# Spectral and pointwise convolution, two spline layers, GELU and residual add

A Trainium2 kernel in raw Bass, and a series of changes to it. Each change is traced through the code, then its result is given.

The kernel first computes Fourier modes and group statistics of each image, mixes the modes with complex weights, and writes inverse row data to DRAM. `second_half` then walks 128 tiles of 1024 columns: TensorE forms `y_ps` from the convolution and the row data, and two spline layers follow, each a sum of 15 products accumulated in PSUM. At step i TensorE runs `y` of tile i + 2, layer 0 of tile i + 1 and layer 1 of tile i, while ScalarE and VectorE prepare the features those products read. ScalarE applies GELU into `act_out`, a GpSimd DMA accumulates `x` onto it, and an SP DMA stores it to `out`. Counting semaphores order all of this, and `steps` passes an index `i`, a runtime value in the rolled loop, together with a Python number `like` that decides which waits are emitted.

## The inputs

The reference program's inputs, by name, type and shape:

~~~text
x: float32 [16, 64, 128, 128]
L0_conv_spec_w1_r: float32 [64, 64, 16, 16]
L0_conv_spec_w1_i: float32 [64, 64, 16, 16]
L0_conv_spec_w2_r: float32 [64, 64, 16, 16]
L0_conv_spec_w2_i: float32 [64, 64, 16, 16]
L0_conv_conv_w: float32 [64, 64]
L0_conv_conv_b: float32 [64]
L0_conv_k1_base: float32 [64, 64]
L0_conv_k1_spline: float32 [64, 64, 8]
L0_conv_k1_scaler: float32 [64, 64]
L0_conv_k2_base: float32 [64, 64]
L0_conv_k2_spline: float32 [64, 64, 8]
L0_conv_k2_scaler: float32 [64, 64]
~~~

## The kernel

This version passes the check below. Parts that the changes do not touch are left out, as marked.

~~~python
from contextlib import ExitStack
import numpy as np
import concourse.bass as bass
from concourse import mybir
F32 = mybir.dt.float32
ALU = mybir.AluOpType
ACT = mybir.ActivationFunctionType
AX = mybir.AxisListType
P = 128
B, C, H, W = 16, 64, 128, 128
G = 32
CG = C // G
MODES = 16
EPS = 1e-5
ORDER, GRID = 3, 5
KNOT = 2.0 / GRID
NB = GRID + ORDER
EDGE = (NB + ORDER) * KNOT / 2
KNOTS = [(k + 0.5) * KNOT for k in range(NB // 2 + 1)]
NK = len(KNOTS)
F_SILU, F_X, F_ABS, F_CUBES, F_SQUARE, F_CUBE = 0, 1, 2, 3, 3 + 2 * NK, 4 + 2 * NK
NF = 5 + 2 * NK
NS = MODES + 1
NU = 2 * MODES + 1
CH_GRP = 8
N_GRP = C // CH_GRP
MIX_ROWS = 8
MIX_BUFS = 3
MIX_CHUNKS = 2 * MODES // MIX_ROWS
S_BANK = 8
PAIRS = B // 2
TN = 1024
TH = TN // W
TILES_PAIR = H * W // TN
TILES = PAIRS * TILES_PAIR
MM = 512
RING = 2
HH = TH // 2
# ... lines 39 to 61 left out
def build(nc, x, w1_r, w1_i, w2_r, w2_i, conv_w, conv_b, k1_base, k1_spline, k1_scaler,
          k2_base, k2_spline, k2_scaler, dft_h, dft_w, inv_h, inv_w, pick, ident, out):
    modes_dram = nc.dram_tensor("modes_scratch", [2 * MODES, 2 * B, MODES * C], F32, kind="Internal").ap()
    rows_dram = nc.dram_tensor("rows_scratch", [B, H, 2 * MODES * C], F32, kind="Internal").ap()
    with ExitStack() as keep:
        def held(name, shape):
            return keep.enter_context(nc.sbuf_tensor(name, shape, F32))
# ... lines 69 to 78 left out
        x_loaded = keep.enter_context(nc.semaphore("x_loaded"))
        rows_loaded = keep.enter_context(nc.semaphore("rows_loaded"))
        inverse_rows(nc, locals())
        second_half(nc, locals())
def first_half(nc, t):
    with ExitStack() as ctx:
        def sb(name, shape):
            return ctx.enter_context(nc.sbuf_tensor(name, shape, F32))
# ... lines 87 to 91 left out
        with ExitStack() as inner:
            t["rs_signed"] = inner.enter_context(nc.sbuf_tensor("rs_signed", [P, 2, B], F32))
            t["mix_w"] = [inner.enter_context(nc.sbuf_tensor(f"mix_w{i}", [P, C, MIX_ROWS, MODES], F32))
                          for i in range(MIX_BUFS)]
            t["modes_doubled"] = [inner.enter_context(nc.semaphore(f"modes_doubled{i}")) for i in range(2)]
            t["mix_loaded"] = [inner.enter_context(nc.semaphore(f"mix_loaded{k}")) for k in range(MIX_CHUNKS)]
            statistics(nc, t)
            mix_modes(nc, t)
def load_mix_part(nc, t, k, part, o0, n_o):
    half, rows = k // (MODES // MIX_ROWS), k % (MODES // MIX_ROWS) * MIX_ROWS
    src = ((t["w1_r"], t["w1_i"]), (t["w2_r"], t["w2_i"]))[half][part]
    nc.sync.dma_start(t["mix_w"][k % MIX_BUFS][part * C:(part + 1) * C, bass.ds(o0, n_o)],
                      src[:, bass.ds(o0, n_o), rows:rows + MIX_ROWS, :]).then_inc(t["mix_loaded"][k], 16)
def place(j):
    if isinstance(j, int):
        return j // TILES_PAIR, j % TILES_PAIR, j % RING, j % 2
    return (j >> 4) & (PAIRS - 1), j & (TILES_PAIR - 1), j & (RING - 1), j & 1
def tile_in_dram(a, pair, k):
    v = a.rearrange("(p i) c (t h) w -> p (i c) t (h w)", i=2, h=TH)
    return v[bass.ds(pair, 1), :, bass.ds(k, 1), :].rearrange("p c t n -> (p c) (t n)")
def load_tile(sp, t, where):
    pair, k, slot, par = where
    x_in = t["x"].rearrange("(p i) c (t n h) w -> p t n c i (h w)", i=2, n=2, h=HH)
    rows_in = t["rows_dram"].rearrange("(p i) (t n h) (q o) -> p i t n q h o", i=2, n=2, h=HH, o=C)
    for n in range(2):
        dst = t["x_ring"][n * C:(n + 1) * C, bass.ds(slot, 1), :].rearrange("c a (i m) -> c (a i) m", i=2)
        sp.dma_start(dst, x_in[bass.ds(pair, 1), bass.ds(k, 1), n].rearrange("p t c i m -> (p t c) i m"))\
          .then_inc(t["x_loaded"], 16)
        for i in range(2):
            at = n * C + i * 2 * MODES
            dst = t["rows_t"][at:at + 2 * MODES, bass.ds(par, 1), :, :].rearrange("q a h o -> q (a h) o")
            sp.dma_start(dst, rows_in[bass.ds(pair, 1), i, bass.ds(k, 1), n].rearrange("p t q h o -> (p t q) h o"))\
              .then_inc(t["rows_loaded"], 16)
def prepare_weights(nc, t):
    conv_two, conv_bias, kan_w, inv_w_sb = t["conv_two"], t["conv_bias"], t["kan_w"], t["inv_w_sb"]
    with ExitStack() as ctx:
        def sb(name, shape):
            return ctx.enter_context(nc.sbuf_tensor(name, shape, F32))
        def sem(name):
            return ctx.enter_context(nc.semaphore(name))
        PAD = ORDER + 1
# ... lines 133 to 142 left out
        turned = [ctx.enter_context(nc.psum_tensor(f"turned{i}", [P, C], F32)) for i in range(2)]
# ... lines 144 to 149 left out
        def _(sp):
            loads = [(eye[:], t["ident"])]
            for l, (b_, s_, c_) in enumerate(((t["k1_base"], t["k1_spline"], t["k1_scaler"]),
                                              (t["k2_base"], t["k2_spline"], t["k2_scaler"]))):
                loads += [(spline[l][:], s_), (scaler[l][:], c_), (mats[l][:, F_SILU, 0, :], b_)]
            loads += [(conv_nat[:, d, :], t["conv_w"]) for d in range(2)]
            for dst, src in loads:
                sp.dma_start(dst, src).then_inc(natural_loaded, 16)
            for d in range(2):
                sp.dma_start(conv_bias[d * C:(d + 1) * C, :],
                             t["conv_b"].rearrange("(c a) -> c a", a=1)).then_inc(consts_loaded, 16)
            sp.dma_start(inv_w_sb[:], t["inv_w"]).then_inc(consts_loaded, 16)
            sp.wait_ge(natural_loaded, 16 * len(loads))
            for l in range(2):
                sp.wait_ge(bias_ready, l + 1)
                sp.dma_start(t["kan_b"][l][C:P, :], t["kan_b"][l][0:C, :]).then_inc(consts_loaded, 16)
            sp.wait_ge(consts_loaded, 80)
        n_loads = 1 + 2 * 3 + 2
        @block.vector
        def _(dve):
            links = [0]
            def link(ins):
                links[0] += 1
                ins.then_inc(worked, 1)
                dve.wait_ge(worked, links[0])
# ... lines 175 to 177 left out
            for l in range(2):
# ... lines 179 to 222 left out
                nc.vector.tensor_copy(m[:, F_ABS, :], first)
                nc.vector.tensor_reduce(t["kan_b"][l][0:C, :], zero, AX.X, ALU.add).then_inc(bias_ready, 1)
                link(nc.vector.memset(both[l][:], 0.0))
                nc.vector.tensor_copy(mats[l][:, :, 1, :], mats[l][:, :, 0, :]).then_inc(doubled, 1)
# ... lines 227 to 233 left out
        def _(pe):
            pe.wait_ge(natural_loaded, 16 * n_loads)
            pe.wait_ge(doubled, 2)
            for n, (l, f) in enumerate(jobs):
                src = conv_nat[:] if l is None else mats[l][:, f, :, :]
                if n >= 2:
                    pe.wait_ge(turn_kept, n - 1)
                nc.tensor.matmul(turned[n % 2][:], src.rearrange("o d i -> o (d i)"), eye[:],
                                 start=True, stop=True).then_inc(turn_done, 1)
def forward(nc, t):
    modes, stats = t["modes"], t["stats"]
    with ExitStack() as ctx:
        def sb(name, shape):
            return ctx.enter_context(nc.sbuf_tensor(name, shape, F32))
        def sem(name):
            return ctx.enter_context(nc.semaphore(name))
        PARTS = 8
        QC = C // PARTS
# ... lines 252 to 255 left out
        along_h = [ctx.enter_context(nc.psum_tensor(f"along_h{i}", [P, CH_GRP, NU], F32)) for i in range(4)]
        along_w = [ctx.enter_context(nc.psum_tensor(f"along_w{i}", [C, S_BANK, 2, 2 * MODES], F32)) for i in range(3)]
# ... lines 258 to 265 left out
        def _(sp):
            def load(par, b):
                for q in range(PARTS):
                    src = t["x"][b].rearrange("c h w -> h c w") if isinstance(b, int) else \
                        t["x"][bass.ds(b, 1)].rearrange("a c h w -> h (a c) w")
                    sp.dma_start(img[:, par, q * QC:(q + 1) * QC, :],
                                 src[:, q * QC:(q + 1) * QC, :]).then_inc(img_loaded[par][q], 16)
            sp.dma_start(dft_h_sb[:], t["dft_h"]).then_inc(tables_loaded, 16)
            sp.dma_start(dft_w_sb[:], t["dft_w"]).then_inc(tables_loaded, 16)
            load(0, 0)
            load(1, 1)
            with sp.Fori(1, B // 2) as b2:
                for par in range(2):
                    sp.wait_ge(modes_kept, 2 * b2 + par)
                    load(par, 2 * b2 + par)
        @block.vector
        def _(dve):
            with dve.Fori(0, B // 2) as b2:
                for par in range(2):
                    b = 2 * b2 + par
                    for q in range(PARTS):
                        dve.wait_ge(img_loaded[par][q], 16 * (b2 + 1))
                        for g in range(q * QC // CG, (q + 1) * QC // CG):
                            ins = nc.vector.bn_stats(stats[:, bass.ds(b, 1), g, :],
                                                     img[:, par, CG * g:CG * (g + 1), :].rearrange("p c w -> p (c w)"))
                    dve.wait_ge(along_w_done, b + 1)
                    for i in range(3):
                        n = min(S_BANK, NS - S_BANK * i)
                        ins = nc.vector.tensor_copy(
                            modes[0:C, S_BANK * i:S_BANK * i + n, :, :, bass.ds(b, 1)].rearrange("p s g m b -> p (s g m) b"),
                            along_w[i][:, 0:n, :, :].rearrange("p s g (m b) -> p (s g m) b", b=1))
                    ins.then_inc(modes_kept, 1)
        @block.tensor
        def _(pe):
            pe.sem_inc(modes_kept, 1)
            pe.wait_ge(tables_loaded, 32)
            with pe.Fori(0, B // 2) as b2:
                for par in range(2):
                    b = 2 * b2 + par
                    for g in range(N_GRP):
                        if g % (QC // CH_GRP) == 0:
                            pe.wait_ge(img_loaded[par][g * CH_GRP // QC], 16 * (b2 + 1))
                        pe.wait_ge(freq_ready, N_GRP * b + (g + 1))
                        for c in range(CH_GRP):
                            ins = nc.tensor.matmul(along_h[g % 4][:, c, :], img[:, par, CH_GRP * g + c, :],
                                                   dft_h_sb[:], start=True, stop=True)
                        ins.then_inc(along_h_done, 1)
                    pe.wait_ge(freq_ready, N_GRP * b + (N_GRP + 4))
                    pe.wait_ge(modes_kept, b + 1)
                    for s in range(NS):
                        dst = along_w[s // S_BANK][:, s % S_BANK, :, :].rearrange("p g m -> p (g m)")
                        ins = nc.tensor.matmul(dst, freq[:, par, s, :], dft_w_sb[:, 0, :],
                                               start=True, stop=(s == 0))
                        if s > 0:
                            ins = nc.tensor.matmul(dst, freq[:, par, MODES + s, :], dft_w_sb[:, 1, :],
                                                   start=False, stop=True)
                    ins.then_inc(along_w_done, 1)
        @block.scalar
        def _(act):
            act.sem_inc(freq_ready, 4)
            with act.Fori(0, B // 2) as b2:
                for par in range(2):
                    b = 2 * b2 + par
                    for g in range(N_GRP):
                        act.wait_ge(along_h_done, N_GRP * b + (g + 1))
                        nc.scalar.activation(freq[:, par, :, CH_GRP * g:CH_GRP * (g + 1)],
                                             along_h[g % 4][:].rearrange("p c u -> p u c"),
                                             ACT.Copy).then_inc(freq_ready, 1)
def statistics(nc, t):
    modes, stats = t["modes"], t["stats"]
    conv_two, conv_bias, image_rs, pair_bias = t["conv_two"], t["conv_bias"], t["image_rs"], t["pair_bias"]
    with ExitStack() as ctx:
        def sb(name, shape):
            return ctx.enter_context(nc.sbuf_tensor(name, shape, F32))
        def sem(name):
            return ctx.enter_context(nc.semaphore(name))
# ... lines 342 to 357 left out
        ps_mean = ctx.enter_context(nc.psum_tensor("ps_mean", [P, B, G], F32))
        ps_var = ctx.enter_context(nc.psum_tensor("ps_var", [P, B, G], F32))
        ps_bias = [ctx.enter_context(nc.psum_tensor(f"ps_bias{i}", [P, PAIRS], F32)) for i in range(2)]
# ... lines 361 to 366 left out
        def _(sp):
            sp.dma_start(pick_sb[:], t["pick"]).then_inc(pick_loaded, 16)
            for k, ss in enumerate((slice(0, S_BANK), slice(S_BANK, NS))):
                for part in range(2):
                    src = modes[0:C, ss, :, part * MODES:(part + 1) * MODES, :]
                    dst = modes[C:P, ss, :, (1 - part) * MODES:(2 - part) * MODES, :]
                    sp.dma_start(dst.rearrange("p s g k b -> p (s g) (k b)"),
                                 src.rearrange("p s g k b -> p (s g) (k b)")).then_inc(t["modes_doubled"][k], 16)
                for part in range(2):
                    load_mix_part(nc, t, k, part, 0, C)
        @block.tensor
        def _(pe):
            pe.wait_ge(set_up, 2)
            for eo in range(2):
                ins = nc.tensor.matmul(ps_mean[:], avg[:], stats[:, :, :, 3 * eo + 1], start=(eo == 0), stop=(eo == 1))
            ins.then_inc(mean_done, 1)
            pe.wait_ge(dev_ready, 1)
            for eo in range(2):
                nc.tensor.matmul(ps_var[:], avg_sq[:], stats[:, :, :, 3 * eo + 2], start=(eo == 0), stop=False)
            for eo in range(2):
                ins = nc.tensor.matmul(ps_var[:], avg_sq[:], dev_sq[:, eo], start=False, stop=(eo == 1))
            ins.then_inc(var_done, 1)
            pe.wait_ge(rm_ready, 1)
            for i in range(2):
                rows = slice(i * C, (i + 1) * C)
                ins = nc.tensor.matmul(ps_bias[i][rows, :], conv_two[rows, :], pair_rm[rows, :], start=True, stop=True,
                                       tile_position=(i * C, i * C))
            ins.then_inc(bias_done, 1)
        @block.scalar
        def _(act):
            act.wait_ge(var_ready, 1)
            nc.scalar.activation(root[:], var[:], ACT.Sqrt).then_inc(root_ready, 1)
        @block.vector
        def _(dve):
            links = [0]
            def link(ins):
                links[0] += 1
                ins.then_inc(chain, 1)
                dve.wait_ge(chain, links[0])
# ... lines 406 to 412 left out
            nc.vector.scalar_tensor_tensor(out=dev_sq[:], in0=dev[:], scalar=float(n_half), in1=dev[:],
                                           op0=ALU.mult, op1=ALU.mult).then_inc(dev_ready, 1)
            def pick_own(k, src, dst):
                link(nc.vector.tensor_tensor(picked[:, k], src[:], pick_sb[:].unsqueeze(1).to_broadcast([P, B, G]),
                                             ALU.mult))
                link(nc.vector.tensor_reduce(dst[:], picked[:, k], AX.X, ALU.add))
# ... lines 419 to 450 left out
def mix_modes(nc, t):
    modes, modes_dram, rs_signed = t["modes"], t["modes_dram"], t["rs_signed"]
    with ExitStack() as ctx:
        def sb(name, shape):
            return ctx.enter_context(nc.sbuf_tensor(name, shape, F32))
        def sem(name):
            return ctx.enter_context(nc.semaphore(name))
        normed = [sb(f"normed{i}", [P, MODES + 1, 2, B]) for i in range(2)]
        mixed = [sb(f"mixed{i}", [2 * B, MODES * C]) for i in range(2)]
        ps = [ctx.enter_context(nc.psum_tensor(f"mix_ps{i}", [C, 2, MM], F32)) for i in range(2)]
# ... lines 461 to 464 left out
        CHUNK = MIX_ROWS // 2
        @block.vector
        def _(dve):
            nc.vector.memset(normed[0][:, MODES, :, :], 0.0).then_inc(cleared, 1)
            nc.vector.memset(normed[1][:, MODES, :, :], 0.0).then_inc(cleared, 1)
            for quarter in range(4):
                half, x0 = quarter // 2, quarter % 2 * S_BANK
                if quarter == 1:
                    dve.wait_ge(t["modes_doubled"][1], 32)
                with dve.Fori(0, S_BANK // 2) as x2:
                    for u in range(2):
                        xx = 2 * x2 + (u + x0)
                        s = xx if half == 0 else xx * -1 + MODES
                        dve.wait_ge(mix_done, xx + (MODES * half + 1))
                        nc.vector.tensor_tensor(
                            normed[u][:, 0:MODES, :, :].rearrange("p k r b -> p r k b"),
                            modes[:, bass.ds(s, 1), half, :, :].rearrange("p s (r k) b -> p (s r) k b", r=2),
                            rs_signed[:].unsqueeze(2).to_broadcast([P, 2, MODES, B]),
                            ALU.mult).then_inc(normed_ready, 1)
        @block.tensor
        def _(pe):
            pe.sem_inc(mix_done, 2)
            pe.wait_ge(cleared, 2)
            for k in range(MIX_CHUNKS):
                pe.wait_ge(t["mix_loaded"][k], 32 if k < 2 else 16 * MIX_ROWS)
                with pe.Fori(0, CHUNK) as x2:
                    for u in range(2):
                        row = 2 * x2 + u
                        pe.wait_ge(normed_ready, row + (MIX_ROWS * k + 1))
                        pe.wait_ge(mix_kept, row + (MIX_ROWS * k + 1))
                        for ky in range(MODES):
                            ins = nc.tensor.matmul(
                                ps[u][:, ky // 8, (ky % 8) * C:(ky % 8 + 1) * C],
                                normed[u][:, ky:ky + 2, :, :].rearrange("p k r b -> p (k r b)"),
                                t["mix_w"][k % MIX_BUFS][:, :, bass.ds(row, 1), ky].rearrange("p o x -> p (o x)"),
                                start=True, stop=True)
                        ins.then_inc(mix_done, 1)
        @block.scalar
        def _(act):
            act.sem_inc(mix_kept, 2)
            act.sem_inc(stored[0], 16)
            act.sem_inc(stored[1], 16)
            with act.Fori(0, MODES) as x2:
                for u in range(2):
                    act.wait_ge(mix_done, 2 * x2 + (u + 3))
                    act.wait_ge(stored[u], 16 * (x2 + 1))
                    nc.scalar.activation(mixed[u][:], ps[u][0:2 * B, :, :].rearrange("p a n -> p (a n)"),
                                         ACT.Copy).then_inc(mix_kept, 1)
        @block.sync
        def _(sp):
            for k in range(MIX_CHUNKS):
                if MIX_BUFS <= k + 2 < MIX_CHUNKS:
                    sp.wait_ge(mix_done, MIX_ROWS * k + 2)
                with sp.Fori(0, CHUNK) as x2:
                    for u in range(2):
                        n = 2 * x2 + (u + MIX_ROWS * k)
                        sp.wait_ge(mix_kept, n + 3)
                        sp.dma_start(modes_dram[bass.ds(n, 1)].rearrange("a q f -> (a q) f"),
                                     mixed[u][:]).then_inc(stored[u], 16)
                        if k + 2 < MIX_CHUNKS:
                            load_mix_part(nc, t, k + 2, u, x2 * (C // CHUNK), C // CHUNK)
            for u in range(2):
                sp.wait_ge(stored[u], 16 * (MODES + 1))
def inverse_rows(nc, t):
    modes_dram, rows_dram = t["modes_dram"], t["rows_dram"]
    with ExitStack() as ctx:
        def sb(name, shape):
            return ctx.enter_context(nc.sbuf_tensor(name, shape, F32))
        def sem(name):
            return ctx.enter_context(nc.semaphore(name))
        K = 4 * MODES
        BANKS = 2 * MODES * C // MM
# ... lines 537 to 539 left out
        ps = [[ctx.enter_context(nc.psum_tensor(f"rows_ps{u}{k}", [H, MM], F32)) for k in range(BANKS)]
# ... lines 541 to 549 left out
        def _(sp):
            def load(pair, p):
                for u in range(2):
                    sp.dma_start(spec[p][u * K:(u + 1) * K, :],
                                 src[:, bass.ds(2 * pair + u, 1), :].rearrange("k b f -> k (b f)"))\
                      .then_inc(spec_loaded[p], 16)
            def store(pair, p, u):
                sp.dma_start(rows_dram[bass.ds(2 * pair + u, 1)].rearrange("a h f -> (a h) f"),
                             rows[p][u][:]).then_inc(rows_stored[p][u], 16)
            for u in range(2):
                sp.dma_start(inv_h_sb[u][u * K:(u + 1) * K], t["inv_h"]).then_inc(inv_h_loaded, 16)
            load(0, 0)
            load(1, 1)
            with sp.Fori(0, PAIRS // 2 - 1) as pair2:
                for p in range(2):
                    pair = 2 * pair2 + p
                    for u in range(2):
                        sp.wait_ge(rows_kept[u], BANKS * pair + 2 * BANKS)
                        store(pair, p, u)
                    load(pair + 2, p)
            for u in range(2):
                sp.wait_ge(rows_stored[0][u], 32)
            load_tile(sp, t, place(0))
            for pair in range(PAIRS - 2, PAIRS):
                for u in range(2):
                    sp.wait_ge(rows_kept[u], BANKS * (pair + 2))
                    store(pair, pair % 2, u)
                if pair == PAIRS - 2:
                    sp.wait_ge(t["x_loaded"], 32)
                    sp.wait_ge(t["rows_loaded"], 64)
                    load_tile(sp, t, place(1))
            for p in range(2):
                for u in range(2):
                    sp.wait_ge(rows_stored[p][u], 16 * (PAIRS // 2 + 1))
        @block.tensor
        def _(pe):
            pe.wait_ge(inv_h_loaded, 32)
            pe.wait_ge(inv_h_zero, 2)
            with pe.Fori(0, PAIRS // 2) as pair2:
                for p in range(2):
                    pair = 2 * pair2 + p
                    pe.wait_ge(spec_loaded[p], 32 * (pair2 + 1))
                    for k in range(BANKS):
                        for u in range(2):
                            pe.wait_ge(rows_kept[u], BANKS * pair + (k + 1))
                            part, cols = k // (BANKS // 2), k % (BANKS // 2) * MM
                            nc.tensor.matmul(ps[u][k][:], inv_h_sb[u][:, part, :], spec[p][:, cols:cols + MM],
                                             start=True, stop=True).then_inc(rows_done[u], 1)
        def keep(eng, u, copy):
            eng.sem_inc(rows_kept[u], BANKS)
            for p in range(2):
                eng.sem_inc(rows_stored[p][u], 16)
            with eng.Fori(0, PAIRS // 2) as pair2:
                for p in range(2):
                    eng.wait_ge(rows_stored[p][u], 16 * (pair2 + 1))
                    for k in range(BANKS):
                        eng.wait_ge(rows_done[u], 2 * BANKS * pair2 + (BANKS * p + k + 1))
                        copy(rows[p][u][:, k * MM:(k + 1) * MM], ps[u][k][:]).then_inc(rows_kept[u], 1)
        @block.scalar
        def _(act):
            keep(act, 0, lambda dst, src_: nc.scalar.activation(dst, src_, ACT.Copy))
        @block.vector
        def _(dve):
            for u in range(2):
                other = slice((1 - u) * K, (2 - u) * K)
                nc.vector.memset(inv_h_sb[u][other], 0.0).then_inc(inv_h_zero, 1)
            keep(dve, 1, nc.vector.tensor_copy)
def second_half(nc, t):
    x, out, kan_w, kan_b, conv_two, inv_w_sb, image_rs, pair_bias = (
        t[n] for n in ("x", "out", "kan_w", "kan_b", "conv_two", "inv_w_sb", "image_rs", "pair_bias"))
    x_ring, rows, x_loaded, rows_loaded = (t[n] for n in ("x_ring", "rows_t", "x_loaded", "rows_loaded"))
    with ExitStack() as ctx:
        def sb(name, shape):
            return ctx.enter_context(nc.sbuf_tensor(name, shape, F32))
        def ps(name):
            return ctx.enter_context(nc.psum_tensor(name, [P, TN], F32))
        def sem(name):
            return ctx.enter_context(nc.semaphore(name))
        consts = [sb(f"consts{p}", [P, 1]) for p in range(2)]
        conv_t = [sb(f"conv_t{p}", [P, P]) for p in range(2)]
        X = [sb(f"X{l}", [P, TN]) for l in range(2)]
        S = [sb(f"S{l}", [P, TN]) for l in range(2)]
        clipped = [sb(f"clipped{l}", [P, TN]) for l in range(2)]
        size = [sb(f"size{l}", [P, TN]) for l in range(2)]
        square = [sb(f"square{l}", [P, TN]) for l in range(2)]
        offset = [[sb(f"offset{l}{q}", [P, TN]) for q in range(NK)] for l in range(2)]
        cube = [[sb(f"cube{q}{side}", [P, TN]) for side in "rl"] for q in range(NK)]
        inner_cube = sb("inner_cube", [P, TN])
        act_out = sb("act_out", [P, TN])
        knot = [sb(f"knot{q}", [P, 1]) for q in range(NK)]
        y_ps, l2_ps = ps("y_ps"), ps("l2_ps")
        l1_ps = [ps("l1_ps0"), ps("l1_ps1")]
        out_stored = sem("out_stored")
        consts_ready, conv_ready, knots_ready = sem("consts_ready"), sem("conv_ready"), sem("knots_ready")
        y_done = sem("y_done")
        X_ready = [sem("X0_ready"), sem("X1_ready")]
        S_ready = [sem("S0_ready"), sem("S1_ready")]
        clip_ready = [sem("clip0_ready"), sem("clip1_ready")]
        size_ready = [sem("size0_ready"), sem("size1_ready")]
        offset_ready = [sem("offset0_ready"), sem("offset1_ready")]
        square_ready = [sem("square0_ready"), sem("square1_ready")]
        cube_ready = [sem("cube0_ready"), sem("cube1_ready")]
        used = [sem("used0"), sem("used1")]
        USES = NK + 1
        gelu_ready = sem("gelu_ready")
        x_added = sem("x_added")
        seen, seen_by_sp, seen_by_pool = sem("seen"), sem("seen_by_sp"), sem("seen_by_pool")
        first, last = -1, TILES - 1
        LOOP0, LOOP1 = 2, TILES - 4
        assert (LOOP1 - LOOP0) % 2 == 0
        def steps(eng, body):
            for i in range(first, LOOP0):
                body(i, i)
            with eng.Fori(0, (LOOP1 - LOOP0) // 2) as turn:
                for u in range(2):
                    body(2 * turn + (LOOP0 + u), LOOP0 + u)
            for i in range(LOOP1, last + 1):
                body(i, i)
        def work(i, like):
            return [(0, i + 1, like + 1)] * (like < last) + [(1, i, like)] * (like >= 0)
        def following(i, like, layer):
            if layer == 0 and like >= 0:
                return 1, i, like, False
            if layer == 0:
                return 0, i + 2, like + 2, True
            if like + 2 <= last:
                return 0, i + 2, like + 2, False
            if like + 1 <= last:
                return 1, i + 1, like + 1, True
            return None
        def tile_of(ring, j):
            slot = j % RING if isinstance(j, int) else j & (RING - 1)
            return ring[:, slot, :] if isinstance(slot, int) else ring[:, bass.ds(slot, 1), :].rearrange("p a n -> p (a n)")
        block = ctx.enter_context(nc.Block())
        @block.sync
        def _(sp):
            def store(where):
                sp.dma_start(tile_in_dram(out, *where[:2]), act_out[:]).then_inc(out_stored, 16)
            AHEAD = 4
            for j in range(2, AHEAD):
                sp.wait_ge(y_done, j)
                load_tile(sp, t, place(j))
            with sp.Fori(AHEAD, TILES) as j:
                loaded, stored = place(j), place(j - AHEAD)
                sp.wait_ge(y_done, j)
                sp.sem_inc(seen_by_sp, 1)
                load_tile(sp, t, loaded)
                sp.wait_ge(x_added, 16 * (j - (AHEAD - 1)))
                store(stored)
            for j in range(TILES - AHEAD, TILES):
                sp.wait_ge(x_added, 16 * (j + 1))
                store(place(j))
            sp.wait_ge(out_stored, 16 * TILES)
        @block.gpsimd
        def _(pool):
            with pool.Fori(0, TILES) as j:
                pool.wait_ge(gelu_ready, j + 1)
                pool.sem_inc(seen_by_pool, 1)
                pool.dma_start(act_out[:], tile_in_dram(x, *place(j)[:2]), accum_op=ALU.add).then_inc(x_added, 16)
        @block.vector
        def _(dve):
            def prepare(j, par, like):
                pair = j // TILES_PAIR if isinstance(j, int) else (j >> 4) & (PAIRS - 1)
                if like >= 2:
                    dve.wait_ge(y_done, j - 1)
                    dve.wait_ge(S_ready[0], j - 1)
                nc.vector.tensor_copy(consts[par][:], pair_bias[:, bass.ds(pair, 1)]).then_inc(consts_ready, 1)
                for i in range(2):
                    nc.vector.tensor_scalar(conv_t[par][:, i * C:(i + 1) * C], conv_two[:],
                                            image_rs[:, bass.ds(2 * pair + i, 1)], None, ALU.mult).then_inc(conv_ready, 1)
            def clip(layer, tile, like):
                dve.wait_ge(X_ready[layer], tile + 1)
                if like >= 1:
                    dve.wait_ge(used[layer], USES * tile - (USES - 1))
                    dve.wait_ge(cube_ready[layer], (2 * NK + 1) * tile)
                nc.vector.tensor_scalar(clipped[layer][:], X[layer][:], -EDGE, EDGE,
                                        ALU.max, ALU.min).then_inc(clip_ready[layer], 1)
            def cubes(layer, tile, like, q):
                dve.wait_ge(offset_ready[layer], NK * tile + (q + 1))
                before = (1, tile - 2, like - 2) if layer == 0 else (0, tile + 1, like + 1)
                if like == 1 and layer == 0:
                    before = (0, tile - 1, like - 1)
                if like == last and layer == 1:
                    before = (1, tile - 1, like - 1)
                if before[2] >= 0:
                    dve.wait_ge(used[before[0]], USES * before[1] + (q + 1))
                for side, (a, op) in enumerate(((KNOTS[q], ALU.max), (-KNOTS[q], ALU.min))):
                    nc.vector.scalar_tensor_tensor(out=cube[q][side][:], in0=clipped[layer][:], scalar=a,
                                                   in1=offset[layer][q][:], op0=op,
                                                   op1=ALU.mult).then_inc(cube_ready[layer], 1)
                return before
            def cube_of_x(layer, tile, like, before):
                dve.wait_ge(square_ready[layer], tile + 1)
                if before[2] >= 0:
                    dve.wait_ge(used[before[0]], USES * before[1] + USES)
                nc.vector.tensor_tensor(inner_cube[:], clipped[layer][:], square[layer][:],
                                        ALU.mult).then_inc(cube_ready[layer], 1)
            def step(i, like):
                for layer, tile, like_ in work(i, like):
                    after = following(i, like, layer)
                    for q in range(NK):
                        before = cubes(layer, tile, like_, q)
                        if q == 1 and after and not after[3]:
                            clip(*after[:3])
                        if q == 2 and layer == 0 and like + 3 <= last:
                            prepare(i + 3, (like + 3) % 2, like + 3)
                    cube_of_x(layer, tile, like_, before)
                    if after and after[3]:
                        clip(*after[:3])
            for j in range(2):
                prepare(j, j, j)
            for q in range(NK):
                nc.vector.memset(knot[q][:], -KNOTS[q]).then_inc(knots_ready, 1)
            clip(0, 0, 0)
            steps(dve, step)
        @block.scalar
        def _(act):
            def take(layer, tile, par, like):
                if layer == 0:
                    act.wait_ge(y_done, tile + 1)
                    act.wait_ge(consts_ready, tile + 1)
                    src, bias = y_ps, consts[par][:, 0:1]
                else:
                    act.wait_ge(used[0], USES * tile + USES)
                    src, bias = l1_ps[par], kan_b[0][:, 0:1]
                if like >= 1:
                    act.wait_ge(clip_ready[layer], tile)
                nc.scalar.activation(X[layer][:], src[:], ACT.Identity, bias=bias).then_inc(X_ready[layer], 1)
                if like >= 1:
                    act.wait_ge(used[layer], USES * tile - (USES - 1))
                nc.scalar.activation(S[layer][:], src[:], ACT.Silu, bias=bias).then_inc(S_ready[layer], 1)
            def squares(layer, tile, like):
                act.wait_ge(clip_ready[layer], tile + 1)
                nc.scalar.activation(size[layer][:], clipped[layer][:], ACT.Abs).then_inc(size_ready[layer], 1)
                act.wait_ge(size_ready[layer], tile + 1)
                for q in range(NK):
                    nc.scalar.activation(offset[layer][q][:], size[layer][:], ACT.Square,
                                         bias=knot[q][:, 0:1]).then_inc(offset_ready[layer], 1)
                if like >= 1:
                    act.wait_ge(used[layer], USES * tile)
                nc.scalar.activation(square[layer][:], size[layer][:], ACT.Square).then_inc(square_ready[layer], 1)
            def gelu(j, like):
                act.wait_ge(used[1], USES * j + USES)
                if like >= 1:
                    act.wait_ge(out_stored, 16 * j)
                nc.scalar.activation(act_out[:], l2_ps[:], ACT.Gelu, bias=kan_b[1][:, 0:1]).then_inc(gelu_ready, 1)
            def step(i, like):
                for layer, tile, like_ in work(i, like):
                    after = following(i, like, layer)
                    if after:
                        take(after[0], after[1], after[2] % 2, after[2])
                    if layer == 0 and like >= 1:
                        gelu(i - 1, like - 1)
                    if after:
                        squares(*after[:3])
                if like == last:
                    gelu(last - 1, last - 1)
                    gelu(last, last)
            act.wait_ge(knots_ready, NK)
            take(0, 0, 0, 0)
            squares(0, 0, 0)
            steps(act, step)
        @block.tensor
        def _(pe):
            def y(j, par, like):
                pe.wait_ge(x_loaded, 32 * (j + 1))
                pe.wait_ge(rows_loaded, 64 * (j + 1))
                pe.wait_ge(conv_ready, 2 * (j + 1))
                if not isinstance(j, int) or j > 0:
                    pe.wait_ge(S_ready[0], j)
                pe.sem_inc(seen, 1)
                src = tile_of(x_ring, j)
                for n in range(2):
                    for i in range(2):
                        half, image = slice(n * C, (n + 1) * C), slice(i * C, (i + 1) * C)
                        nc.tensor.matmul(y_ps[image, n * MM:(n + 1) * MM], conv_t[par][half, image],
                                         src[half, i * MM:(i + 1) * MM], start=True, stop=False, skip_group_check=True,
                                         tile_position=(n * C, i * C))
                for h in range(HH):
                    for n in range(2):
                        for i in range(2):
                            half, image = slice(n * C, (n + 1) * C), slice(i * C, (i + 1) * C)
                            at = n * MM + h * W
                            ins = nc.tensor.matmul(y_ps[image, at:at + W], rows[half, par, h, :], inv_w_sb[half, i, :],
                                                   start=False, stop=(h == HH - 1), skip_group_check=True,
                                                   tile_position=(n * C, i * C))
                ins.then_inc(y_done, 1)
            def product(dst, layer, f, src):
                pe.sem_inc(seen, 1)
                for n in range(TN // MM):
                    for r in range(2):
                        rows_, cols = slice(r * C, (r + 1) * C), slice(n * C, (n + 1) * C)
                        ins = nc.tensor.matmul(dst[cols, r * MM:(r + 1) * MM], kan_w[layer][rows_, f, :],
                                               src[rows_, n * MM:(n + 1) * MM], start=(f == 0), stop=(f == NF - 1),
                                               tile_position=(r * C, n * C))
                return ins
            def step(i, like):
                if like + 2 <= last:
                    y(i + 2, like % 2, like)
                for layer, tile, like_ in work(i, like):
                    dst = l1_ps[like_ % 2] if layer == 0 else l2_ps
                    pe.wait_ge(S_ready[layer], tile + 1)
                    if layer == 0 and like_ >= 2:
                        pe.wait_ge(S_ready[1], tile - 1)
                    if layer == 1 and like_ >= 1:
                        pe.wait_ge(gelu_ready, tile)
                    product(dst, layer, F_SILU, S[layer])
                    pe.wait_ge(size_ready[layer], tile + 1)
                    product(dst, layer, F_X, clipped[layer])
                    product(dst, layer, F_ABS, size[layer])
                    for q in range(NK):
                        for side in range(2):
                            pe.wait_ge(cube_ready[layer], (2 * NK + 1) * tile + (2 * q + side + 1))
                            ins = product(dst, layer, F_CUBES + 2 * q + side, cube[q][side])
                        ins.then_inc(used[layer], 1)
                    pe.wait_ge(square_ready[layer], tile + 1)
                    product(dst, layer, F_SQUARE, square[layer])
                    pe.wait_ge(cube_ready[layer], (2 * NK + 1) * tile + (2 * NK + 1))
                    product(dst, layer, F_CUBE, inner_cube).then_inc(used[layer], 1)
            y(0, 0, -2)
            steps(pe, step)
_INS = ["x", "spec_w1_r", "spec_w1_i", "spec_w2_r", "spec_w2_i", "conv_w", "conv_b", "k1_base", "k1_spline",
        "k1_scaler", "k2_base", "k2_spline", "k2_scaler"]
def kernel(**inputs):
    import numpy as _np
    import concourse.bacc as _bacc
    from concourse import mybir as _mybir
    from concourse.bass_utils import run_bass_kernel_spmd as _run
    nc = _bacc.Bacc("TRN2", target_bir_lowering=False, num_devices=1)
    arrays, args = {}, []
    for name in _INS:
        a = _np.ascontiguousarray(inputs[name if name == "x" else f"L0_conv_{name}"])
        arrays[f"in_{name}_dram"] = a
        args.append(nc.dram_tensor(f"in_{name}_dram", a.shape, _mybir.dt.from_np(a.dtype), kind="ExternalInput").ap())
    for name, a in tables().items():
        arrays[f"{name}_dram"] = a
        args.append(nc.dram_tensor(f"{name}_dram", a.shape, _mybir.dt.from_np(a.dtype), kind="ExternalInput").ap())
    out = nc.dram_tensor("out_0_dram", (B, C, H, W), _mybir.dt.float32, kind="ExternalOutput").ap()
    build(nc, *args, out)
    r = _run(nc, [arrays], core_ids=[0])
    return r.results[0]["out_0_dram"]
~~~

## The check

Each version is built for the chip and then run in the instruction-level simulator with its race detector on. The run must end, and the outputs must be finite and agree with the reference within bounds. A version can fail by a data race (a PSUM bank conflict among them), a semaphore race, a deadlock, NaN or inf, wrong values, a read of memory that it has not written, or a refusal by the build. The simulator fills memory that was never written with NaN and refuses most reads of bytes that still belong to an earlier tile.

## Change 1, to the kernel above

~~~diff
--- before.py
+++ after.py
@@ -635,11 +635,11 @@
         offset = [[sb(f"offset{l}{q}", [P, TN]) for q in range(NK)] for l in range(2)]
         cube = [[sb(f"cube{q}{side}", [P, TN]) for side in "rl"] for q in range(NK)]
         inner_cube = sb("inner_cube", [P, TN])
-        act_out = sb("act_out", [P, TN])
+        act_out = sb("act_out", [P, 2, TN])
         knot = [sb(f"knot{q}", [P, 1]) for q in range(NK)]
-        y_ps, l2_ps = ps("y_ps"), ps("l2_ps")
-        l1_ps = [ps("l1_ps0"), ps("l1_ps1")]
-        out_stored = sem("out_stored")
+        y_ps, l1_ps = ps("y_ps"), ps("l1_ps")
+        l2_ps = [ps("l2_ps0"), ps("l2_ps1")]
+        out_stored = [sem("out_stored0"), sem("out_stored1")]
         consts_ready, conv_ready, knots_ready = sem("consts_ready"), sem("conv_ready"), sem("knots_ready")
         y_done = sem("y_done")
         X_ready = [sem("X0_ready"), sem("X1_ready")]
@@ -652,10 +652,10 @@
         used = [sem("used0"), sem("used1")]
         USES = NK + 1
         gelu_ready = sem("gelu_ready")
-        x_added = sem("x_added")
+        x_added = [sem("x_added0"), sem("x_added1")]
         seen, seen_by_sp, seen_by_pool = sem("seen"), sem("seen_by_sp"), sem("seen_by_pool")
         first, last = -1, TILES - 1
-        LOOP0, LOOP1 = 2, TILES - 4
+        LOOP0, LOOP1 = 4, TILES - 4
         assert (LOOP1 - LOOP0) % 2 == 0
         def steps(eng, body):
             for i in range(first, LOOP0):
@@ -683,29 +683,34 @@
         block = ctx.enter_context(nc.Block())
         @block.sync
         def _(sp):
-            def store(where):
-                sp.dma_start(tile_in_dram(out, *where[:2]), act_out[:]).then_inc(out_stored, 16)
+            def store(j, where, par):
+                sp.wait_ge(x_added[par], 8 * (j - par) + 16)
+                sp.dma_start(tile_in_dram(out, *where[:2]), act_out[:, par, :]).then_inc(out_stored[par], 16)
             AHEAD = 4
             for j in range(2, AHEAD):
                 sp.wait_ge(y_done, j)
                 load_tile(sp, t, place(j))
-            with sp.Fori(AHEAD, TILES) as j:
-                loaded, stored = place(j), place(j - AHEAD)
-                sp.wait_ge(y_done, j)
-                sp.sem_inc(seen_by_sp, 1)
-                load_tile(sp, t, loaded)
-                sp.wait_ge(x_added, 16 * (j - (AHEAD - 1)))
-                store(stored)
+            with sp.Fori(AHEAD // 2, TILES // 2) as turn:
+                for par in range(2):
+                    j = 2 * turn + par
+                    loaded, stored = place(j), place(j - AHEAD)
+                    sp.wait_ge(y_done, j)
+                    sp.sem_inc(seen_by_sp, 1)
+                    load_tile(sp, t, loaded)
+                    store(j - AHEAD, stored, par)
             for j in range(TILES - AHEAD, TILES):
-                sp.wait_ge(x_added, 16 * (j + 1))
-                store(place(j))
-            sp.wait_ge(out_stored, 16 * TILES)
+                store(j, place(j), j % 2)
+            for par in range(2):
+                sp.wait_ge(out_stored[par], 8 * TILES)
         @block.gpsimd
         def _(pool):
-            with pool.Fori(0, TILES) as j:
-                pool.wait_ge(gelu_ready, j + 1)
-                pool.sem_inc(seen_by_pool, 1)
-                pool.dma_start(act_out[:], tile_in_dram(x, *place(j)[:2]), accum_op=ALU.add).then_inc(x_added, 16)
+            with pool.Fori(0, TILES // 2) as turn:
+                for par in range(2):
+                    j = 2 * turn + par
+                    pool.wait_ge(gelu_ready, j + 1)
+                    pool.sem_inc(seen_by_pool, 1)
+                    pool.dma_start(act_out[:, par, :], tile_in_dram(x, *place(j)[:2]),
+                                   accum_op=ALU.add).then_inc(x_added[par], 16)
         @block.vector
         def _(dve):
             def prepare(j, par, like):
@@ -771,7 +776,7 @@
                     src, bias = y_ps, consts[par][:, 0:1]
                 else:
                     act.wait_ge(used[0], USES * tile + USES)
-                    src, bias = l1_ps[par], kan_b[0][:, 0:1]
+                    src, bias = l1_ps, kan_b[0][:, 0:1]
                 if like >= 1:
                     act.wait_ge(clip_ready[layer], tile)
                 nc.scalar.activation(X[layer][:], src[:], ACT.Identity, bias=bias).then_inc(X_ready[layer], 1)
@@ -790,15 +795,17 @@
                 nc.scalar.activation(square[layer][:], size[layer][:], ACT.Square).then_inc(square_ready[layer], 1)
             def gelu(j, like):
                 act.wait_ge(used[1], USES * j + USES)
-                if like >= 1:
-                    act.wait_ge(out_stored, 16 * j)
-                nc.scalar.activation(act_out[:], l2_ps[:], ACT.Gelu, bias=kan_b[1][:, 0:1]).then_inc(gelu_ready, 1)
+                if like >= 2:
+                    act.wait_ge(out_stored[like % 2], 8 * (j - like % 2))
+                nc.scalar.activation(act_out[:, like % 2, :], l2_ps[like % 2][:], ACT.Gelu,
+                                     bias=kan_b[1][:, 0:1]).then_inc(gelu_ready, 1)
             def step(i, like):
                 for layer, tile, like_ in work(i, like):
                     after = following(i, like, layer)
                     if after:
                         take(after[0], after[1], after[2] % 2, after[2])
-                    if layer == 0 and like >= 1:
+                    if layer == 0 and like >= 2 and like % 2 == 0:
+                        gelu(i - 2, like - 2)
                         gelu(i - 1, like - 1)
                     if after:
                         squares(*after[:3])
@@ -847,12 +854,12 @@
                 if like + 2 <= last:
                     y(i + 2, like % 2, like)
                 for layer, tile, like_ in work(i, like):
-                    dst = l1_ps[like_ % 2] if layer == 0 else l2_ps
+                    dst = l1_ps if layer == 0 else l2_ps[like_ % 2]
                     pe.wait_ge(S_ready[layer], tile + 1)
-                    if layer == 0 and like_ >= 2:
-                        pe.wait_ge(S_ready[1], tile - 1)
-                    if layer == 1 and like_ >= 1:
-                        pe.wait_ge(gelu_ready, tile)
+                    if layer == 0 and like_ >= 1:
+                        pe.wait_ge(S_ready[1], tile)
+                    if layer == 1 and like_ >= 2:
+                        pe.wait_ge(gelu_ready, tile - 1)
                     product(dst, layer, F_SILU, S[layer])
                     pe.wait_ge(size_ready[layer], tile + 1)
                     product(dst, layer, F_X, clipped[layer])
~~~

The change doubles `act_out` and `l2_ps` by tile parity, makes `l1_ps` single, splits `out_stored` and `x_added` by parity, and issues `gelu` in pairs on even steps. Two things are to be checked: whether the engines' waits on `S_ready[1]`, `gelu_ready` and `used` protect `l1_ps` and `l2_ps` without forming a cycle, and whether each `gelu` overwrites its `act_out` half only after that half's previous store.

PE's layer 0 products write `l1_ps`; `take(1, ...)` reads it, and its second activation increments `S_ready[1]`. Layer 0 of tile t waits `S_ready[1]` at t, so tile t - 1 has been read. At step i that needs `take(1, i)`, which waits `used[0]` at 6i + 6 and `used[1]` at 6i - 5, both produced in PE step i - 1. Layer 1 of tile i waits `gelu_ready` at i - 1, so the GELU of tile i - 2 has read that `l2_ps`. The pair issued before `squares(1, i)` needs at most `used[1]` 6i, again from PE step i - 1. Each of these waits leads back to PE step i - 1 or earlier, so they close no circle.

`gelu` of tile j, parity p, waits `out_stored[p]` at 8(j - p), which is 16 for each of the (j - p)/2 earlier stores of that half. The loop's `like` values are 4 and 5, so its GELUs carry 2 and 3 and emit the wait; 0 and 1 occur only at step 2, for the first writers. `store` of j - 2 needs the GELU of j - 2, which ACT issues earlier, and follows the load of j + 2, where there is one, which needs `y(j + 1)` from PE step j - 1, so the wait can be met.

Verdict: it passes the check.

Result: the version passed the check.

## Change 2, on top of change 1

~~~diff
--- before.py
+++ after.py
@@ -655,7 +655,7 @@
         x_added = [sem("x_added0"), sem("x_added1")]
         seen, seen_by_sp, seen_by_pool = sem("seen"), sem("seen_by_sp"), sem("seen_by_pool")
         first, last = -1, TILES - 1
-        LOOP0, LOOP1 = 4, TILES - 4
+        LOOP0, LOOP1 = 2, TILES - 4
         assert (LOOP1 - LOOP0) % 2 == 0
         def steps(eng, body):
             for i in range(first, LOOP0):
@@ -685,6 +685,7 @@
         def _(sp):
             def store(j, where, par):
                 sp.wait_ge(x_added[par], 8 * (j - par) + 16)
+                sp.sem_inc(seen_by_sp, 1)
                 sp.dma_start(tile_in_dram(out, *where[:2]), act_out[:, par, :]).then_inc(out_stored[par], 16)
             AHEAD = 4
             for j in range(2, AHEAD):
~~~

The change lowers `LOOP0` from 4 to 2, so the rolled loop passes 2 and 3 as `like`, and adds a `seen_by_sp` increment before the DMA in `store`. Two things are to be checked: whether PE's layer 1 products in the loop wait on `gelu_ready` before overwriting `l2_ps`, and whether every `gelu` in the loop that reuses an `act_out` half waits on `out_stored`.

With `LOOP0` at 2 the loop makes 61 turns, and `like` is 2 or 3. PE's layer 1 entry in `work` carries that number, and its guard is `like_ >= 2`. Each such product waits `gelu_ready` at `tile - 1`, which covers the last reader of its `l2_ps`. That place holds.

In the even body `like` is always 2, so every turn calls `gelu(i - 2, 0)` and `gelu(i - 1, 1)`. `if like >= 2:` is a Python test, so neither call emits an `out_stored` wait. At i = 4 the second call waits only `used[1]` at 24 and writes half 1, which the `store` of tile 1 reads. PE has by then needed loads through tile 5, and SP issues that load before this store, so nothing makes the read end first.

Half 0 lacks its wait too. The load of tile 5 is queued behind the store of tile 0, however, and the Trainium skill's page "DMA: Bandwidth & Descriptors" says a later descriptor's completion shows earlier reads of that engine's queue finished. Half 1 has no such order: a data race on `act_out`.

Verdict: it fails with a data race.

Result: the version failed with a data race.

~~~text
RaceCondition: Single-core race (core 0)
WRITE(act_out) without proper synchronization with prior op READ(act_out) that updates out_stored1 to 16, but this WRITE only waited on out_stored1 >= 0. The prior op is SDMA packets on HWDGE queue of SP (qSPDynamicHW) engines 0,1,2,3,4,5,6,7,8,9,10,11,12,13,14,15 (#272 on engine 0).
Prior Instruction I-3292 :  SP DMACopy out=[dt.float32@out_0_dram_set:R[SP_tmp_3290][[16384, 128], [1, 1024]], R64[SP_bcreg1_lo:SP_bcreg1_hi]] in=[dt.float32@act_out_set+1024:[[2048, 128], [1, 1024]], R64[SP_bcreg1_lo:SP_bcreg1_hi]] queue=qSPDynamicHW mode=Copy oob_is_err=True cce_op=AluOpType.bypass single_packet=False ant_dge_precooked=True  update:S[out_stored1]+=16
[cut]
~~~

## Change 3, on top of change 1

~~~diff
--- before.py
+++ after.py
@@ -685,6 +685,7 @@
         def _(sp):
             def store(j, where, par):
                 sp.wait_ge(x_added[par], 8 * (j - par) + 16)
+                sp.sem_inc(seen_by_sp, 1)
                 sp.dma_start(tile_in_dram(out, *where[:2]), act_out[:, par, :]).then_inc(out_stored[par], 16)
             AHEAD = 4
             for j in range(2, AHEAD):
@@ -804,8 +805,7 @@
                     after = following(i, like, layer)
                     if after:
                         take(after[0], after[1], after[2] % 2, after[2])
-                    if layer == 0 and like >= 2 and like % 2 == 0:
-                        gelu(i - 2, like - 2)
+                    if layer == 0 and like >= 1:
                         gelu(i - 1, like - 1)
                     if after:
                         squares(*after[:3])
~~~

The change issues one `gelu` per step, for the preceding tile, instead of two on even steps, and adds a `seen_by_sp` increment in `store`. Two things are to be checked: whether each tile, the last two included, gets exactly one `gelu` with its own parity, and whether the `out_stored` wait in `gelu` protects `act_out` and can always be met by stores issued in `sync`.

`layer == 0` appears in `work` for every step below 127. With `like >= 1`, steps 1 to 126 call `gelu(i - 1, like - 1)` for tiles 0 to 125, and `if like == last:` adds 126 and 127: 128 calls, in tile order. The loop starts at i = 4 with `like` 4 and 5 and advances i by 2, so `like - 1` is 3 or 4 and has the parity of `i - 1`. Each call reads its own `l2_ps` and writes its own half.

A call for tile j, parity p, waits `out_stored[p]` at 8(j - p), the full 16 of each earlier store of that half. Only tiles 0 and 1, in static steps 1 and 2, skip it, and they have no predecessor. Up to tile 125 the call stands in ACT step j + 1. The `store` of j - 2 needs the GELU of j - 2 from ACT step j - 1 and, ahead of it on SP, `y_done` at j + 2 from PE step j - 1. For tiles 126 and 127 the count is 1008, reached by the static stores of 124 and 125. The added increment of `seen_by_sp` feeds no wait.

Verdict: it passes the check.

Result: the version passed the check.
